# A change to a kernel

A Trainium2 kernel in Tile for eight cores. Each change is traced through the code before it is run; then its result is given, and at the end why.

## The inputs

From the reference program:

~~~python
kernel_name = 'mk_recurrent_d2_jaxref_r8_7eacc9'
~~~

The reference program's inputs, by name, type and shape, before any split over the cores:

~~~text
L0_attn_x: bfloat16 [4, 512, 128]
L0_attn_Wq: bfloat16 [128, 128]
L0_attn_Wk: bfloat16 [128, 128]
L0_attn_Wv: bfloat16 [128, 128]
L0_attn_Wo: bfloat16 [128, 128]
L0_attn_bo: bfloat16 [128]
L0_attn_wk_comp: bfloat16 [16]
L0_attn_wv_comp: bfloat16 [16]
L0_attn_pe: bfloat16 [16, 128]
L0_attn_Wg: bfloat16 [128, 3]
L0_attn_bg: bfloat16 [3]
L0_ffn_W1: bfloat16 [8, 128, 512]
L0_ffn_b1: bfloat16 [8, 512]
L0_ffn_W2: bfloat16 [8, 512, 128]
L0_ffn_b2: bfloat16 [8, 128]
L0_ffn_Wr: bfloat16 [128, 8]
L0_ffn_br: bfloat16 [8]
L1_attn_ln_w: bfloat16 [128]
L1_attn_ln_b: bfloat16 [128]
L1_attn_W_qkv: bfloat16 [128, 384]
L1_attn_b_qkv: bfloat16 [384]
L1_attn_W_proj: bfloat16 [128, 128]
L1_attn_b_proj: bfloat16 [128]
L1_ffn_gate_w: bfloat16 [128, 8]
L1_ffn_gate_b: bfloat16 [8]
L1_ffn_w1: bfloat16 [8, 128, 512]
L1_ffn_b1: bfloat16 [8, 512]
L1_ffn_w2: bfloat16 [8, 512, 128]
L1_ffn_b2: bfloat16 [8, 128]
~~~

## The kernel

This version passes the check below. Parts that the changes do not touch are left out, as marked.

~~~python
import contextlib
import functools
import ml_dtypes
import numpy as np
import concourse.bass as bass
import concourse.tile as tile
from concourse import mybir
from concourse.libnrt import (
    PhysicalAddress,
    get_dma_mask_from_physical,
    logical_to_physical_core_id,
)
F32 = mybir.dt.float32
BF = mybir.dt.bfloat16
U32 = mybir.dt.uint32
AF = mybir.ActivationFunctionType
ALU = mybir.AluOpType
AX = mybir.AxisListType
BIG = 1.0e30
SCALE = float(1.0 / np.sqrt(8.0))
EPS = 1e-5
GROUPS = [list(range(8))]
ACT_SET = 6
def input_shard_spec():
    return {"L0_attn_x": (("core_a", "core_b"), None, None)}
def _bf(a):
    return np.ascontiguousarray(a.astype(ml_dtypes.bfloat16))
@functools.cache
def _tables():
# ... lines 30 to 33 left out
    for half in range(2):
        pos = np.concatenate([(1 - half) * 256 + np.arange(256), half * 256 + np.arange(256)])
        ang = pos[:, None].astype(np.float32) * inv[None, :]
        C, S = np.cos(ang), np.sin(ang)
        cs.append(np.concatenate([C.T[f_of_d], S.T[f_of_d]], axis=1))
        r = np.arange(32)[:, None]
        mk = np.zeros((32, 8, 96), np.float32)
        kk = np.arange(64)[None, :]
        n = np.arange(32)[None, :]
        for j in range(8):
            ok = (kk <= r + 32) & (kk > r)
# ... lines 45 to 49 left out
        mask.append(np.tile(mk.reshape(32, 768), (4, 1)))
        stab.append(half * 256 + 32 * np.arange(8)[None, :] + (d % 32)[:, None])
    ang = np.arange(512)[:, None].astype(np.float32) * inv[None, :]
    trig = np.concatenate([np.cos(ang), np.sin(ang)], axis=1).reshape(4, 128, 8).transpose(1, 0, 2)
    ident = np.eye(128, dtype=np.float32)
# ... lines 55 to 58 left out
    A = np.zeros((128, 4, 112), np.float32)
    for i in range(4):
        for j in range(4):
            A[32 * i + 3 * j + 0, j, 0:64] = 1
            A[32 * i + 3 * j + 1, j, 64:96] = 1
            A[32 * i + 3 * j + 2, j, 96:112] = 1
    c4 = np.arange(4)[None, :]
    hm = (((d % 32) // 8)[:, None] == c4).astype(np.float32)
    em = ((d % 32)[:, None] == (8 * c4 + 8) % 32).astype(np.float32)
    fm = (f_of_d[:, None] == c4).astype(np.float32)
    ind = ((d // 16)[:, None] == np.arange(8)[None, :]).astype(np.float32)
    ind16 = (d[:, None] == (d % 16)[None, :]).astype(np.float32)
    com_a = np.concatenate([ident, ind16, hm, fm, ind, trig.reshape(128, 32)], axis=1)
    com_b = np.concatenate([rep, A.reshape(128, 448)], axis=1)
    cneg = np.tile((-1e-30 * (np.arange(8) + 1))[None, :], (128, 1))
    iota8 = np.tile(np.arange(8)[None, :], (128, 1))
    kk16 = np.tile((np.arange(16) % 8)[None, :], (128, 1))
# ... lines 76 to 78 left out
def _ranks(arm):
    base = arm.logical - arm.logical % 8
    phys = [logical_to_physical_core_id(base + q, arm.node_id_4, trn_type="TRN2") for q in range(8)]
    return arm.logical % 8, phys
def _target(arm, rank):
    me, phys = _ranks(arm)
    pa = PhysicalAddress.from_phys(phys[rank], node_id=arm.node_id_4)
    return dict(
        pid=pa.pnc,
        routing_id=pa.rid,
        dma_engine_mask=get_dma_mask_from_physical(int(arm) % 128, phys[rank]),
    )
def kernel(tc, ins, outs):
    nc = tc.nc
    out = outs[0]
    v, sc, g, te = nc.vector, nc.scalar, nc.gpsimd, nc.tensor
# ... lines 95 to 103 left out
    with sb_cm as sb:
        cnt = [0]
        pools = {}
        def T(shape, dt=BF, name=None):
            cnt[0] += 1
            return sb.tile(list(shape), dt, name=f"{name or 't'}_{cnt[0]}")
        def psum(tag):
            def alloc(shape, dt=F32):
                cnt[0] += 1
                return pools[tag].tile(list(shape), dt, name=f"{tag}_{cnt[0]}", tag=tag)
            return alloc
        PS, PF, ACC = psum("ps"), psum("pf"), psum("acc")
        EP, RP, OX, FB = psum("ep"), psum("rp"), psum("ox"), psum("ff")
        def mm(o, l, r, start, stop, chk=False):
            return te.matmul(o, l, r, start=start, stop=stop, skip_group_check=not chk)
# ... lines 119 to 122 left out
        sc.dma_start(out=com[:], in_=t_com_a[:, :])
# ... lines 124 to 142 left out
        cneg, iota8, kk16 = hf[:, 0:8], hf[:, 8:16], hf[:, 16:32]
        hm32, em32, id8, spos = hf[:, 32:36], hf[:, 36:40], hf[:, 40:48], hf[:, 48:56]
        sc.dma_start(out=W3[:, 256:384], in_=ins["L0_attn_Wv"][:, :])
        W1s, W2s = [], []
        for L in range(2):
            W1s.append(T([128, 8, 512], BF, f"w1_{L}"))
            W2s.append(T([128, 8, 4, 128], BF, f"w2_{L}"))
        def load_w(L, n1, n2):
            for hh in range(2):
                es = slice(4 * hh, 4 * hh + 4)
                nc.sync.dma_start(out=W1s[L][:, es, :], in_=ins[n1][es, :, :].rearrange("e p h -> p e h"))
            for hh in range(2):
                es = slice(4 * hh, 4 * hh + 4)
                nc.sync.dma_start(
                    out=W2s[L][:, es, :, :], in_=ins[n2][es, :, :].rearrange("e (p c) d -> p e c d", c=4)
                )
# ... lines 159 to 161 left out
        v.memset(pe[:], 0.0)
        rowb = T([128, 400], BF, "rowb")
        v.memset(rowb[:], 0.0)
        b1t = T([128, 8, 4], BF, "b1t")
        b1p = T([128, 512], BF, "b1p")
# ... lines 167 to 171 left out
        g.dma_start(out=Wgr[:, 3:11], in_=ins["L0_ffn_Wr"][:, :])
        g.dma_start(out=rowb[0:1, 0:3], in_=ins["L0_attn_bg"][:].unsqueeze(0))
        g.dma_start(out=rowb[0:1, 3:11], in_=ins["L0_ffn_br"][:].unsqueeze(0))
        g.dma_start(out=pe[0:16, :], in_=ins["L0_attn_pe"][:, :])
        g.dma_start(out=b1p[0:8, :], in_=ins["L0_ffn_b1"][:, :])
# ... lines 177 to 189 left out
        g.dma_start(out=b2pad[0:8, :], in_=ins["L0_ffn_b2"][:, :])
        g.dma_start(out=rowb[0:1, 16:144], in_=ins["L0_attn_bo"][:].unsqueeze(0))
        Wo = T([128, 128], BF, "Wo")
        nc.sync.dma_start(out=Wo[:], in_=ins["L0_attn_Wo"][:, :])
        xo = T([128, 2, 128], BF, "xo")
        nc.sync.dma_start(
            out=xo[:],
            in_=x_in[0, bass.ds(half * 256, 256), :].rearrange("(t p) d -> p t d", p=128),
        )
        Wqkv = T([128, 384], BF, "Wqkv")
        nc.sync.dma_start(out=Wqkv[:], in_=ins["L1_attn_W_qkv"][:, :])
        load_w(1, "L1_ffn_w1", "L1_ffn_w2")
        Wp = T([128, 128], BF, "Wp")
        nc.sync.dma_start(out=Wp[:], in_=ins["L1_attn_W_proj"][:, :])
        lnwb = T([128, 2], BF, "lnwb")
        bqk = T([128, 2], BF, "bqk")
        bv = T([1, 128], BF, "bv")
        gw = T([128, 8], BF, "gw")
        gb = T([128, 8], BF, "gb")
# ... lines 209 to 229 left out
        every = nc.dram_tensor("gathered", [1792, 128], BF)
# ... lines 231 to 236 left out
        def rsqrt(var, rows, scale=1.0, bias=EPS, sgn=-0.5, name="rs"):
            l = T([128, rows], F32, name + "l")
            bt = T([128, 1], F32, name + "b")
            v.memset(bt[:], bias)
            sc.activation(l[:], var, AF.Ln, scale=scale, bias=bt[:])
            r = T([128, rows], F32, name)
            sc.activation(r[:], l[:], AF.Exp, scale=sgn)
            return r, l
# ... lines 245 to 249 left out
        Wl = T([128, 384], BF, "Wl")
        bcol = T([128, 2], F32, "bcol")
        bqm = T([128, 4], F32, "bqm")
        x1 = T([128, 2, 128], F32, "x1")
        xnT = T([128, 512], BF, "xnT")
        def l0():
            mv = T([128, 4, 2], F32, "mv")
            xn = T([128, 4, 128], BF, "xn")
            for t in range(4):
                st6 = T([128, 6], F32, "st6")
                v.bn_stats(st6[:], xr[:, t, :])
                v.bn_aggr(mv[:, t, :], st6[:])
            rstd, _ = rsqrt(mv[:, :, 1], 4, name="rstd0")
            v.tensor_scalar(w3sp[:, :, 0], w3p[:, :, 1], -1.0, None, ALU.mult)
            v.tensor_copy(w3sp[:, :, 1], w3p[:, :, 0])
            wcx = PS([128, 2])
            mm(wcx[:], ind16, wkv[:], True, True)
            wblk = T([128, 2, 8], F32, "wblk")
# ... lines 268 to 277 left out
            RT = T([128, 4, 72], BF, "RT")
# ... lines 279 to 283 left out
            )
            xTp = PS([128, 512], BF)
            for t in range(4):
                te.transpose(xTp[:, 128 * t : 128 * t + 128], xn[:, t, :], ident)
            v.tensor_copy(RT[:, :, 64:72], wblk[:, 1, :].unsqueeze(1).to_broadcast([128, 4, 8]))
            Gp = PS([128, 4, 80])
            for t in range(4):
                mm(Gp[:, t, 0:72], xn[:, t, :], RT[:, t, :], True, True)
            Gq = PF([128, 8])
            for t in range(4):
                mm(Gq[:], xn[:, t, :], trig[:, t, :], t == 0, t == 3)
            v.tensor_copy(xnT[:, 256:512], xTp[:, bass.ds(half * 256, 256)])
            v.tensor_copy(xnT[:, 0:256], xTp[:, bass.ds((1 - half) * 256, 256)])
            G = T([128, 8, 4, 8], BF, "G")
            sc.activation(G[:], Gp[:, :, 0:64].rearrange("p t (f b) -> p f t b", f=8), AF.Copy)
            Gqs = T([128, 8], BF, "Gqs")
            sc.activation(Gqs[:], Gq[:], AF.Copy)
            sc.activation(xcs[:, 64:96].rearrange("p (t b) -> p t b", t=4), Gp[:, :, 64:72], AF.Copy)
            qp = PS([128, 2, 256])
            mm(qp[:, 0, :], W3[:, 0:128], xnT[:, 256:512], True, True)
            mm(qp[:, 1, :], W3s[:, 0:128], xnT[:, 256:512], True, True)
            pec = PF([128, 1])
            mm(pec[:], pe[:], wkv[:, 0:1], True, True)
            pecs = T([128, 1], F32, "pecs")
# ... lines 308 to 314 left out
            mm(Uq[:], W3s[:, 0:128], Gqs[:, 4:8], False, True)
            lgp = PF([128, 2, 11])
            for t in range(2):
                mm(lgp[:, t, :], xnT[:, 256 + 128 * t : 384 + 128 * t], Wgr[:], True, False)
                mm(lgp[:, t, :], onerow, rowb[:, 0:11], False, True)
            kp = PS([128, 512])
            mm(kp[:], W3[:, 128:256], xnT[:], True, True)
            kp2 = PS([128, 512])
            mm(kp2[:], W3s[:, 128:256], xnT[:], True, True)
            kps = T([128, 2, 512], BF, "kps")
            sc.activation(kps[:, 0, :], kp[:], AF.Copy)
            sc.activation(kps[:, 1, :], kp2[:], AF.Copy)
            lgs = T([128, 2, 11], F32, "lgs")
            sc.activation(lgs[:], lgp[:], AF.Copy)
            Um = T([128, 4, 32], F32, "Um")
            v.tensor_tensor(Um[:], Up[:], fm.unsqueeze(2).to_broadcast([128, 4, 32]), ALU.mult)
# ... lines 331 to 336 left out
            kcs = T([128, 48], BF, "kcs")
            v.tensor_scalar(kcs[:, 0:32], ckf[:], pecs[:], None, ALU.add)
            qsb = T([128, 1], BF, "qsb")
            v.tensor_copy(qsb[:], qsum[:])
# ... lines 341 to 353 left out
            qT = T([128, 256], BF, "qT")
            v.tensor_tensor(qT[:], q12[:, 0, :], q12[:, 1, :], ALU.add)
            qk_s = T([128, 2, 512], BF, "k12")
            pos = T([128, 2, 8], F32, "pos")
            v.scalar_tensor_tensor(
# ... lines 359 to 362 left out
                ALU.mult,
                ALU.add,
            )
            v.tensor_tensor(qk_s[:, 0, :], kps[:, 0, :], Ct, ALU.mult)
            v.tensor_tensor(qk_s[:, 1, :], kps[:, 1, :], St, ALU.mult)
            kT = T([128, 512], BF, "kT")
            v.tensor_tensor(kT[:], qk_s[:, 0, :], qk_s[:, 1, :], ALU.add)
            kall = T([128, 8, 112], BF, "kall")
            hT = T([128, 8, 4, 256], BF, "hT0")
# ... lines 372 to 377 left out
            for i in range(2):
                idx = g.value_load(ix8[0:1, i : i + 1], min_val=0, max_val=31)
                cols.append((idx * 16 + (1 - half) * 256) % 512)
            g.tensor_scalar(qbd[:, :, 3, :], qv, hm32[:, 3:4], None, ALU.mult)
            for i in range(2):
                g.tensor_copy(
# ... lines 384 to 388 left out
            g.tensor_copy(b1f[:], b1t[:])
            g.dma_start(out=lnwb[:, 0:1], in_=ins["L1_attn_ln_w"][:].unsqueeze(1))
            g.dma_start(out=lnwb[:, 1:2], in_=ins["L1_attn_ln_b"][:].unsqueeze(1))
            g.dma_start(out=bqk[:], in_=ins["L1_attn_b_qkv"][0:256].rearrange("(k p) -> p k", p=128))
            g.dma_start(out=bv[:], in_=ins["L1_attn_b_qkv"][256:384].unsqueeze(0))
            g.dma_start(out=gw[:], in_=ins["L1_ffn_gate_w"][:, :])
            g.dma_start(out=gb[:], in_=ins["L1_ffn_gate_b"][:].partition_broadcast(128))
# ... lines 396 to 398 left out
            g.dma_start(out=b2o[32:40, :], in_=ins["L1_ffn_b2"][:, :])
            g.dma_start(out=rowb[0:1, 144:272], in_=ins["L1_attn_b_proj"][:].unsqueeze(0))
            g.memset(V1[:, :, :, 8:9], 1.0)
            g.memset(negm1[:], 0.0)
            g.memset(wpad[:], 0.0)
            def ups(*chunks, on="A", pool=None):
                for ch in chunks:
                    e, c2 = divmod(ch, 2)
                    hp = (pool or PF)([128, 2, 256])
                    fold = ch < 8
                    for k in range(2):
# ... lines 410 to 420 left out
                    for k in range(2):
# ... lines 422 to 424 left out
                        else:
                            v.tensor_scalar(ho[:, k, :], hp[:, k, :], bias, 0.0, ALU.add, ALU.max)
            sc.activation(kall[:, :, 64:96], kcs[:, 0:32].unsqueeze(1).to_broadcast([128, 8, 32]), AF.Copy)
            ups(0, 1)
            for c in range(1, 3):
                sc.activation(qbd[:, :, c, :], qv, AF.Copy, scale=hm32[:, c : c + 1])
            v.tensor_tensor(
                msk2[:, :, 96:112],
# ... lines 433 to 437 left out
            v.tensor_copy(kall[:, :, 32:64], kT[:, 256:512].rearrange("p (j k) -> p j k", j=8))
            v.tensor_scalar(qbd[:, :, 0, :], qv, hm32[:, 0:1], None, ALU.mult)
            rw32 = T([128, 2, 8], F32, "rw32")
            def down(t, eh, pool, on="D"):
                yp = pool([128, 4, 128])
                for k in range(4):
                    e = 4 * eh + k
                    for c in range(4):
                        mm(
                            yp[:, k, :],
                            hT[:, e, c, 128 * t : 128 * t + 128],
                            w2a[:, e, c, :],
                            c == 0,
                            c == 3,
                        )
                es = slice(4 * eh, 4 * eh + 4)
                if on == "A":
                    for k in range(4):
                        e = 4 * eh + k
                        sc.activation(ys0[:, t, e, :], yp[:, k, :], AF.Copy, scale=rw32[:, t, e : e + 1])
                    return
                v.tensor_tensor(
                    ys0[:, t, es, :],
                    yp[:],
                    rwp[:, t, es].unsqueeze(2).to_broadcast([128, 4, 128]),
                    ALU.mult,
                )
            def vproj0(hh):
                vp = ACC([64, 4, 128])
                for k in range(4):
                    j = 4 * hh + k
                    mm(vp[:, k, :], xnT[:, 224 + 32 * j : 288 + 32 * j], W3[:, 256:384], True, True)
                sc.activation(
                    Vw[:, 4 * hh : 4 * hh + 4, :, 0:8],
                    vp[:].rearrange("p j (h d) -> p j h d", h=16),
                    AF.Copy,
                )
            R4 = [T([128, 4, 4, 7], F32, "R") for _ in range(2)]
            G4 = [slice(32 * i, 32 * i + 32) for i in range(4)]
            rps = {}
            def rows(t):
                rps[t] = [PS([128, 4, 112]) for _ in range(4)]
                for i, P in enumerate(G4):
                    mm(rps[t][i][:], rep[P, :], msk2[P, 4 * t : 4 * t + 4, :], True, False)
# ... lines 482 to 491 left out
            def rmax(t, i):
                v.tensor_reduce(
                    R4[t][:, i, :, :],
                    rps[t][i][:].rearrange("p j (s k) -> p j s k", k=16),
                    AX.X,
                    ALU.max,
                )
            def mneg(t):
                R = R4[t]
                M3 = T([128, 4, 4, 3], F32, "M3")
                v.tensor_reduce(M3[:, :, :, 0:1], R[:, :, :, 0:4], AX.X, ALU.max)
                v.tensor_reduce(M3[:, :, :, 1:2], R[:, :, :, 4:6], AX.X, ALU.max)
                v.tensor_copy(M3[:, :, :, 2:3], R[:, :, :, 6:7])
                v.tensor_scalar(
                    negm0[t][:, :, 0:12],
                    M3[:].rearrange("p i j s -> p i (j s)"),
                    -0.1 * BIG,
                    -1.0,
                    ALU.max,
                    ALU.mult,
                )
            def ntr(t):
                nTp = ACC([128, 128], BF)
                te.transpose(nTp[:], negm0[t][:].rearrange("p i r -> p (i r)"), ident)
                return nTp
            def ncopy(nTp):
                nT = T([128, 128], BF, "nT")
                v.tensor_copy(nT[:], nTp[:])
                return nT
            def l0_sc(t, nT, rws):
                tps = {i: PS([112, 4, 128]) for i in rws}
                for k in range(4):
                    j = 4 * t + k
                    for i in rws:
                        mm(tps[i][:, k, :], Aseg[G4[i], k, :], nT[G4[i], :], k == 0, False)
                    for i in rws:
                        mm(tps[i][:, k, :], msk2[G4[i], j, :], rep[G4[i], :], False, False)
                    for i in rws:
                        mm(
                            tps[i][:, k, :],
                            kall[G4[i], j, :],
                            qbd[G4[i], j].rearrange("p c q -> p (c q)"),
                            False,
                            k == 3,
                        )
                return tps
            PTs0 = [T([112, 4, 4, 4, 32], BF, "PT") for _ in range(2)]
            def l0_exp(t, tps):
                for i in tps:
                    sc.activation(
                        PTs0[t][:, i, :, :, :].rearrange("p c j q -> p j c q"),
                        tps[i][:].rearrange("p j (c q) -> p j c q", c=4),
                        AF.Exp,
                        scale=SCALE,
                    )
            def l0_pv(t, PT):
                ow = ACC([128, 16, 9])
                ocs = PS([128, 16, 18])
                for i in range(4):
                    for c in range(4):
                        h = 4 * i + c
                        for k in range(4):
                            te.matmul(
                                ow[32 * k : 32 * k + 32, h, :],
                                PT[0:64, i, c, k, :],
                                Vw[:, 4 * t + k, h, :],
                                start=True,
                                stop=True,
                                skip_group_check=True,
                                tile_position=(0, 32 * k),
                            )
                for i in range(4):
                    for c in range(4):
                        h = 4 * i + c
                        te.matmul(
                            ocs[:, h, :],
                            PT[64:112, i, c, :, :].rearrange("p k q -> p (k q)"),
                            Vcs[64:112, h, :],
                            start=True,
                            stop=True,
                            skip_group_check=True,
                            tile_position=(64, 0),
                        )
                return ow, ocs
            oT = T([128, 256], BF, "oT")
            def l0_norm(t, ow, ocs):
                den = T([128, 3, 16], F32, "den")
                ocv = ocs[:].rearrange("p h (s k) -> p s h k", s=2)
                v.tensor_scalar(den[:, 0:2, :], ocv[:, :, :, 8], 1e-30, None, ALU.max)
                v.tensor_scalar(den[:, 2, :], ow[:, :, 8], 1e-30, None, ALU.max)
                v.reciprocal(den[:], den[:])
                v.tensor_tensor(
                    den[:], den[:], gat[:, t, :].unsqueeze(2).to_broadcast([128, 3, 16]), ALU.mult
                )
                o3 = T([128, 3, 16, 8], BF, "o3")
                v.tensor_tensor(
                    o3[:, 0:2],
                    ocv[:, :, :, 0:8],
                    den[:, 0:2].unsqueeze(3).to_broadcast([128, 2, 16, 8]),
                    ALU.mult,
                )
                v.tensor_tensor(
                    o3[:, 2], ow[:, :, 0:8], den[:, 2].unsqueeze(2).to_broadcast([128, 16, 8]), ALU.mult
                )
                return o3
            def l0_add(o3):
                o01 = T([128, 128], BF, "o01")
                fl = o3[:].rearrange("p s h d -> p s (h d)")
                v.tensor_tensor(o01[:], fl[:, 0], fl[:, 1], ALU.add)
                v.tensor_tensor(o01[:], o01[:], fl[:, 2], ALU.add)
                return o01
            def l0_tr(t, o01):
                oTp = PS([128, 128], BF)
                te.transpose(oTp[:], o01[:], ident)
                v.tensor_copy(oT[:, 128 * t : 128 * t + 128], oTp[:])
            def l0_proj(t):
                s0 = PS([128, 128])
                mm(s0[:], onerow, rowb[:, 16:144], True, False)
                mm(s0[:], oT[:, 128 * t : 128 * t + 128], Wo[:], False, True)
                return s0
            ups(2, pool=ACC)
            sr = T([128, 2, 8], F32, "sr")
            v.tensor_tensor(sr[:], lgs[:, :, 3:11], cneg.unsqueeze(1).to_broadcast([128, 2, 8]), ALU.max)
            glg = T([128, 2, 3], F32, "glg")
            v.tensor_copy(glg[:], lgs[:, :, 0:3])
            m8 = T([128, 2, 8], F32, "m8")
            for t in range(2):
                v.max(m8[:, t, :], sr[:, t, :])
            gmx = T([128, 2], F32, "gmx")
            v.reduce_max(gmx[:], glg[:], axis=AX.X)
            rd = T([128, 2, 8], F32, "rd")
            v.tensor_tensor(rd[:], sr[:], m8[:, :, 0:1].to_broadcast([128, 2, 8]), ALU.subtract)
            v.tensor_tensor(glg[:], glg[:], gmx[:].unsqueeze(2).to_broadcast([128, 2, 3]), ALU.subtract)
            rmask = T([128, 2, 8], F32, "rmask")
            v.tensor_tensor(rmask[:], sr[:], m8[:, :, 1:2].to_broadcast([128, 2, 8]), ALU.is_ge)
            rows(0)
            for i in range(4):
                rmax(0, i)
            rex = T([128, 2, 8], F32, "rex")
            sc.activation(rex[:], rd[:], AF.Exp)
            gex = T([128, 2, 3], F32, "gex")
            sc.activation(gex[:], glg[:], AF.Exp)
            vcp = ACC([128, 128])
            mm(vcp[:], xcs[:], W3[:, 256:384], True, False)
            mm(vcp[:], wvp[:], pe[:], False, True)
            sc.activation(Vcs[64:96, :, 0:8], vcp[64:96, :].rearrange("p (h d) -> p h d", h=16), AF.Copy)
            sc.activation(Vcs[96:112, :, 9:17], vcp[96:112, :].rearrange("p (h d) -> p h d", h=16), AF.Copy)
            vproj0(0)
            vproj0(1)
            ups(3, 4, 5)
            mneg(0)
            v.tensor_tensor(rex[:], rex[:], rmask[:], ALU.mult)
            gsm = T([128, 2], F32, "gsm")
            v.reduce_sum(gsm[:], gex[:], axis=AX.X)
            rows(1)
            nTp0 = ntr(0)
            rmax(1, 0)
            nT0 = ncopy(nTp0)
            for i in range(1, 4):
                rmax(1, i)
            ups(6, 7, 8, 9)
            mneg(1)
            rsum = T([128, 2], F32, "rsum")
            v.reduce_sum(rsum[:], rex[:], axis=AX.X)
            v.reciprocal(gsm[:], gsm[:])
            v.reciprocal(rsum[:], rsum[:])
            gat = T([128, 2, 3], F32, "gat")
            v.tensor_tensor(gat[:], gex[:], gsm[:].unsqueeze(2).to_broadcast([128, 2, 3]), ALU.mult)
            v.tensor_tensor(
                rwp[:, :, 0:8], rex[:], rsum[:].unsqueeze(2).to_broadcast([128, 2, 8]), ALU.mult
            )
            v.tensor_tensor(rw32[:], rex[:], rsum[:].unsqueeze(2).to_broadcast([128, 2, 8]), ALU.mult)
            down(0, 0, ACC)
            nTp1 = ntr(1)
            ups(10)
            ups(11, on="D")
            l0_exp(0, l0_sc(0, nT0, range(4)))
            nT1 = ncopy(nTp1)
            rwTp = ACC([128, 256], BF)
            for t in range(2):
                te.transpose(rwTp[:, 128 * t : 128 * t + 128], rwp[:, t, :], ident)
            rwT = T([128, 256], BF, "rwT")
            v.tensor_copy(rwT[:], rwTp[:])
            ups(12, 13, on="D")
            keep = ACC([128, 512])
            for _ in range(2):
                mm(keep[:], ident, xnT[:], True, True)
            l0_exp(1, l0_sc(1, nT1, (0, 1)))
            ups(14, on="D")
            mm(keep[:], ident, xnT[:], True, True)
            l0_exp(1, l0_sc(1, nT1, (2, 3)))
            ups(15, on="D")
            oo0 = l0_pv(0, PTs0[0])
            o3_0 = l0_norm(0, *oo0)
            down(1, 0, PF, "A")
            o01_0 = l0_add(o3_0)
            down(0, 1, PF, "A")
            bp = PS([128, 132])
            for k in range(2):
                mm(bp[:, k : k + 1], Wqkv[:, 128 * k : 128 * k + 128], lnwb[:, 1:2], True, True)
            mm(bp[0:1, 4:132], lnwb[:, 1:2], Wqkv[:, 256:384], True, True)
            v.tensor_tensor(bcol[:], bp[:, 0:2], bqk[:], ALU.add)
            v.tensor_scalar(bqm[:], hm32, bcol[:, 0:1], None, ALU.mult)
            v.tensor_tensor(rowb[0:1, 272:400], bp[0:1, 4:132], bv[:], ALU.add)
            oo1 = l0_pv(1, PTs0[1])
            o3_1 = l0_norm(1, *oo1)
            down(1, 1, PF, "A")
            l0_tr(0, o01_0)
            o01_1 = l0_add(o3_1)
            lnw32 = T([128, 1], F32, "lnw32")
            g.tensor_copy(lnw32[:], lnwb[:, 0:1])
            g.tensor_scalar(Wl[:], Wqkv[:], lnw32[:], None, ALU.mult)
            y0 = [ACC([128, 128]) for _ in range(2)]
            def y0_terms(t, e0):
                for e in range(e0, e0 + 4):
                    mm(y0[t][:], ident, ys0[:, t, e, :], False, e == 7)
            e1 = T([128, 2, 128], F32, "g0e")
            yc = T([128, 2, 128], F32, "g0y")
            pr = T([128, 2, 128], F32, "g0p")
            def clampy(t):
                v.tensor_scalar(yc[:, t, :], y0[t][:], -40.0, None, ALU.max)
            def sg(t, k):
                e = e1[:, t, :]
                if k == 0:
                    sc.activation(e, yc[:, t, :], AF.Exp, scale=-1.0)
                elif k == 1:
                    sc.activation(e, e, AF.Ln, bias=1.0)
                else:
                    sc.activation(e, e, AF.Exp, scale=-1.0)
            for t in range(2):
                mm(y0[t][:], rwT[:, 128 * t : 128 * t + 128], b2pad[:], True, False)
            y0_terms(0, 0)
            y0_terms(0, 4)
            y0_terms(1, 0)
            s0_0 = l0_proj(0)
            clampy(0)
            sg(0, 0)
            l0_tr(1, o01_1)
            y0_terms(1, 4)
            s0_1 = l0_proj(1)
            ysb = T([128, 2, 128], F32, "g0s")
            clampy(1)
            sg(0, 1)
            sg(1, 0)
            sg(0, 2)
            sg(1, 1)
            sg(1, 2)
            for t, s0 in ((0, s0_0), (1, s0_1)):
                v.tensor_copy(ysb[:, t, :], y0[t][:])
                v.tensor_tensor(pr[:, t, :], ysb[:, t, :], s0[:], ALU.mult)
            for t in range(2):
                v.tensor_tensor(pr[:, t, :], pr[:, t, :], e1[:, t, :], ALU.mult)
                v.tensor_tensor(x1[:, t, :], pr[:, t, :], xo[:, t, :], ALU.add)
        def l1():
            mv1 = T([128, 2, 2], F32, "mv1")
            for t in range(2):
                st6 = T([128, 6], F32, "st6b")
                v.bn_stats(st6[:], x1[:, t, :])
                v.bn_aggr(mv1[:, t, :], st6[:])
            rs, lrs = rsqrt(mv1[:, :, 1], 2, scale=1.0 + EPS, bias=EPS * EPS, name="rs1")
            rstd1, _ = rsqrt(mv1[:, :, 1], 2, name="rstd1")
            irs = T([128, 2], F32, "irs")
            sc.activation(irs[:], lrs[:], AF.Exp, scale=0.5)
            ir2 = T([128, 2], F32, "ir2")
            zn = T([128, 2, 128], BF, "zn")
            z = T([128, 2, 128], F32, "z")
            for t in range(2):
                v.tensor_scalar(zn[:, t, :], x1[:, t, :], mv1[:, t, 0:1], rs[:, t : t + 1], ALU.subtract, ALU.mult)
            v.tensor_tensor(ir2[:], irs[:], rstd1[:], ALU.mult)
            zTp = RP([128, 256], BF)
            for t in range(2):
                te.transpose(zTp[:, 128 * t : 128 * t + 128], zn[:, t, :], ident)
            zT = T([128, 256], BF, "zT")
            v.tensor_copy(zT[:], zTp[:])
            for t in range(2):
                g.tensor_scalar(z[:, t, :], x1[:, t, :], mv1[:, t, 0:1], rstd1[:, t : t + 1], ALU.subtract, ALU.mult)
            for arm in tc.SwitchCoreId([mybir.EngineType.Pool], n=256):
                me, _ = _ranks(arm)
                cc.remote_dma(zoth[:], zT[:], remote_sem=cc.sems[0], **_target(arm, me ^ 1))
                cc.wait_inc(cc.sems[0], 16, acquire=[zoth[:]])
            lp = RP([128, 2, 8])
            for t in range(2):
                mm(lp[:, t, :], zT[:, 128 * t : 128 * t + 128], gw[:], True, True)
            qp1 = FB([128, 256])
            mm(qp1[:], Wl[:, 0:128], zT[:], True, True)
            qb1 = T([128, 4, 256], BF, "qb1")
            def qmask(c):
                sc.activation(
                    qb1[:, c, :], qp1[:], AF.Identity, bias=bqm[:, c : c + 1], scale=hm32[:, c : c + 1]
                )
            k1 = T([128, 512], BF, "k1")
            k1x = T([128, 4, 512], BF, "k1x")
            def kproj(src, o):
                kp_ = (RP if o else EP)([128, 256])
                mm(kp_[:], Wl[:, 128:256], src, True, True)
                sc.activation(k1[:, 256 * o : 256 * o + 256], kp_[:], AF.Identity, bias=bcol[:, 1:2])
                ks = slice(256 * o, 256 * o + 256)
                for c in range(4):
                    g.tensor_scalar(
                        k1x[:, c, ks], k1[:, ks], hm32[:, c : c + 1], em32[:, c : c + 1], ALU.mult, ALU.add
                    )
            def vproj(src, o):
                vp_ = EP([128, 2, 128])
                for t in range(2):
                    mm(vp_[:, t, :], src[:, 128 * t : 128 * t + 128], Wl[:, 256:384], True, False)
                    mm(vp_[:, t, :], onerow, rowb[:, 272:400], False, True)
                return vp_
            def vproj_ev(vp_, o):
                sc.activation(
                    V1[:, 2 * o : 2 * o + 2, :, 0:8], vp_[:].rearrange("p t (h d) -> p t h d", h=16), AF.Copy
                )
            lg = T([128, 2, 8], F32, "lg")
            for t in range(2):
                v.scalar_tensor_tensor(lg[:, t, :], lp[:, t, :], ir2[:, t : t + 1], gb[:], ALU.mult, ALU.add)
            n8 = T([128, 2, 8], F32, "n8")
            i8 = T([128, 2, 8], U32, "i8")
            for t in range(2):
                v.max(n8[:, t, :], lg[:, t, :])
                v.max_index(i8[:, t, :], n8[:, t, :], lg[:, t, :])
            ld = T([128, 2, 8], F32, "ld")
            v.tensor_tensor(ld[:], lg[:], n8[:, :, 0:1].to_broadcast([128, 2, 8]), ALU.subtract)
            qmask(0)
            kproj(zT[:], 0)
            lex = T([128, 2, 8], F32, "lex")
            sc.activation(lex[:], ld[:], AF.Exp)
            d2 = T([128, 2], F32, "d2")
            v.tensor_tensor(d2[:], n8[:, :, 1], n8[:, :, 0], ALU.subtract)
            p2 = T([128, 2], F32, "p2")
            sc.activation(p2[:], d2[:], AF.Exp)
            lsum = T([128, 2], F32, "lsum")
            v.reduce_sum(lsum[:], lex[:], axis=AX.X)
            v.reciprocal(lsum[:], lsum[:])
            i2f = T([128, 2, 2], F32, "i2f")
            v.tensor_copy(i2f[:], i8[:, :, 0:2])
            dif = T([128, 2], F32, "dif")
            v.scalar_tensor_tensor(dif[:], p2[:], 0.0, i2f[:, :, 1], ALU.is_gt, ALU.mult)
            v.tensor_tensor(dif[:], dif[:], i2f[:, :, 0], ALU.max)
            v.tensor_tensor(lsum[:], lsum[:], ir2[:], ALU.mult)
            oh = wpad[:, :, 32:40]
            v.tensor_tensor(
                oh,
                iota8.unsqueeze(1).to_broadcast([128, 2, 8]),
                dif[:].unsqueeze(2).to_broadcast([128, 2, 8]),
                ALU.is_equal,
            )
            v.tensor_tensor(lex[:], lex[:], lsum[:].unsqueeze(2).to_broadcast([128, 2, 8]), ALU.mult)
            v.tensor_tensor(wpad[:, :, 0:8], lex[:], oh, ALU.mult)
            vproj_ev(vproj(zT[:], 0), 0)
            ox = OX([128, 512])
            for _ in range(4):
                mm(ox[:], ident, xnT[:], True, True)
            qmask(1)
            qmask(2)
            kproj(zoth[:], 1)
            vp1 = vproj(zoth[:], 1)
            wTp = RP([128, 256], BF)
            for t in range(2):
                te.transpose(wTp[:, 128 * t : 128 * t + 128], wpad[:, t, :], ident)
            wT = T([128, 256], BF, "wT")
            sc.activation(wT[:], wTp[:], AF.Copy)
            v.tensor_scalar(qb1[:, 3, :], qp1[:], hm32[:, 3:4], bqm[:, 3:4], ALU.mult, ALU.add)
            trq = ox[:, 288:416]
            os_ = [ox[:, 144 * t : 144 * t + 144].rearrange("p (h k) -> p h k", h=16) for t in range(2)]
            res = T([128, 2, 128], BF, "res")
            w1, w2 = W1s[1], W2s[1]
            w1v1 = w1[:].rearrange("p e (q c) -> p e q c", c=4)
            b1ov = b1o[:].rearrange("p (q c) -> p q c", c=4)
            hT1 = T([128, 4, 256], BF, "hT1")
            ys = T([128, 2, 8, 128], BF, "ys")
            us = [(t, c) for t in range(2) for c in range(4)]
            rps, qxs, PTs1, hps, ysr = {}, {}, {}, {}, {}
            def R(u, i):
                t, c = us[u]
                P = slice(32 * i, 32 * i + 32)
                rps[u, i] = RP([128, 512])[:]
                mm(rps[u, i], qb1[P, c, 128 * t : 128 * t + 128], k1[P, :], True, True)
            def r(u, i):
                t, c = us[u]
                row = (8 * c + 8) % 32
                with nc.allow_low_precision(reason="softmax shift"):
                    v.tensor_reduce(negm1[:, t, c, i, row : row + 1], rps[u, i], AX.X, ALU.max, negate=True)
            def TR(u):
                t, c = us[u]
                mm(trq, negm1[:, t, c].rearrange("p i r -> p (i r)"), ident, True, True)
            def QX(u):
                t, c = us[u]
                qx = T([128, 128], BF, "qx")
                v.tensor_tensor(qx[:], trq, qb1[:, c, 128 * t : 128 * t + 128], ALU.add)
                qxs[u] = qx
            def E(u, k):
                t, c = us[u]
                if k == 0:
                    PTs1[u] = T([128, 4, 4, 128], BF, "PT1")
                PT, qx = PTs1[u], qxs[u]
                for i in (2 * k, 2 * k + 1):
                    tp = EP([128, 512])
                    P = slice(32 * i, 32 * i + 32)
                    for kt in range(4):
                        ks = slice(128 * kt, 128 * kt + 128)
                        mm(tp[:, ks], k1x[P, c, ks], qx[P, :], kt == 0, kt == 3)
                    sc.activation(
                        PT[:, i, :, :], tp[:].rearrange("p (a q) -> p a q", a=4), AF.Exp, scale=SCALE
                    )
            def V(u, i0=0, i1=4):
                t, c = us[u]
                for i in range(i0, i1):
                    h = 4 * i + c
                    for kt in range(4):
                        mm(os_[t][:, h, :], PTs1[u][:, i, kt, :], V1[:, kt, h, :], kt == 0, kt == 3)
            def up(n):
                c2, k, part = n // 4, (n // 2) % 2, n % 2
                c = 2 * c2 + k
                if n % 4 == 0:
                    hps[0] = FB([128, 2, 256])
                hp = hps[0]
                for e in range(4 * part, 4 * part + 4):
                    mm(hp[:, k, :], w1v1[:, e, :, c], xe1[:, e, :], e == 0 and k == 0, False)
                if part:
                    mm(hp[:, k, :], b1ov[:, :, c], wT[:], False, True)
                if n % 4 == 3:
                    sc.activation(hT1[:, 2 * c2 : 2 * c2 + 2, :], hp[:], AF.Relu)
            def down(n):
                t, e, part = (n // 2) % 2, 4 * (n // 4), n % 2
                if part == 0:
                    ysr[0] = FB([128, 4, 128])
                yp = ysr[0]
                for c in range(2 * part, 2 * part + 2):
                    mm(yp[:], hT1[:, c, 128 * t : 128 * t + 128], w2[:, e : e + 4, c, :], c == 0, c == 3)
                if part:
                    yr = T([128, 4, 128], BF, "ysr")
                    sc.activation(yr[:], yp[:], AF.Copy)
                    g.tensor_tensor(
                        ys[:, t, e : e + 4, :],
                        yr[:],
                        oh[:, t, e : e + 4].unsqueeze(2).to_broadcast([128, 4, 128]),
                        ALU.mult,
                    )
                    if n < 6:
                        g.tensor_tensor(
                            ys[:, t, e : e + 2, :], ys[:, t, e : e + 2, :], ys[:, t, e + 2 : e + 4, :], ALU.add
                        )
                        g.tensor_tensor(ys[:, t, e, :], ys[:, t, e, :], ys[:, t, e + 1, :], ALU.add)
            def ysum(y1, part):
                if part == 0:
                    for t in range(2):
                        mm(y1[:, t, :], wT[:, 128 * t : 128 * t + 128], b2o[:], t == 0, False)
                    terms = [(0, 0), (1, 0), (0, 4)]
                else:
                    terms = [(1, e) for e in range(4, 8)]
                for t, e in terms:
                    mm(y1[:, t, :], ident, ys[:, t, e, :], False, e == (4, 7)[t])
            def out_norm(t):
                o = os_[t]
                rc = T([128, 16], F32, "rc")
                v.reciprocal(rc[:], o[:, :, 8])
                on = T([128, 128], BF, "on")
                v.tensor_tensor(
                    on[:].rearrange("p (h d) -> p h d", h=16),
                    o[:, :, 0:8],
                    rc[:].unsqueeze(2).to_broadcast([128, 16, 8]),
                    ALU.mult,
                )
                return on
            def out_tr(on):
                oTp = RP([128, 128], BF)
                te.transpose(oTp[:], on[:], ident)
                oT1 = T([128, 128], BF, "oT1")
                v.tensor_copy(oT1[:], oTp[:])
                return oT1
            def out_bias():
                sp = RP([128, 128])
                mm(sp[:], onerow, rowb[:, 144:272], True, False)
                return sp
            def out_proj(sp, oT1):
                mm(sp[:], oT1[:], Wp[:], False, True)
            def send():
                for arm in tc.SwitchCoreId([mybir.EngineType.Pool], n=256):
                    me, phys = _ranks(arm)
                    if me != 0:
                        dst = every[256 * (me - 1) : 256 * me, :].rearrange("(t p) d -> p t d", p=128)
                        cc.remote_dma(dst, res[:], remote_sem=cc.sems[1], **_target(arm, 0))
                    else:
                        n_in = sum(
                            get_dma_mask_from_physical(phys[q], phys[0]).bit_count() for q in range(1, 8)
                        )
                        cc.wait_inc(cc.sems[1], n_in, acquire=[every[:, :]])
            xe1 = T([128, 8, 256], BF, "xe1")
            wb = T([128, 8, 256], BF, "wb")
            def bcast(e0, n, bp_):
                for k in range(n):
                    e = e0 + k
                    mm(bp_[:, k, :], ident[:, e : e + 1].to_broadcast([128, 128]), wT[:], True, True)
                sc.activation(wb[:, e0 : e0 + n, :], bp_, AF.Copy)
            def xmul(e, n, eng):
                eng.tensor_tensor(
                    xe1[:, e : e + n, :],
                    wb[:, e : e + n, :],
                    zT[:].unsqueeze(1).to_broadcast([128, n, 256]),
                    ALU.mult,
                )
# ... lines 992 to 1007 left out
            xmul(2, 2, g)
            e1 = T([128, 2, 128], F32, "g1e")
            yc = T([128, 2, 128], F32, "g1y")
            g1 = T([128, 2, 128], F32, "g1g")
            ups = [functools.partial(up, n) for n in range(8)]
            dns = [functools.partial(down, n) for n in range(8)]
            none = lambda: None
            F = {
                2: (ups[2], ups[3], none),
# ... lines 1017 to 1075 left out
            w0 = T([128, 128], F32, "w0")
            v.tensor_tensor(w0[:], z[:, 0, :], sp0[:], ALU.add)
            V(6)
            sp1 = out_bias()
            ysum(y1, 1)
            v.tensor_scalar(yc[:], y1[:], -40.0, None, ALU.max)
            v.tensor_tensor(w0[:], w0[:], y1[:, 0, :], ALU.mult)
            sc.activation(e1[:], yc[:], AF.Exp, scale=-1.0)
            sc.activation(e1[:], e1[:], AF.Ln, bias=1.0)
            sc.activation(e1[:], e1[:], AF.Exp, scale=-1.0)
            V(7)
            on1 = out_norm(1)
            out_proj(sp1, out_tr(on1))
            v.tensor_tensor(g1[:, 1, :], e1[:, 1, :], y1[:, 1, :], ALU.mult)
            g.tensor_tensor(w0[:], w0[:], e1[:, 0, :], ALU.mult)
            g.tensor_tensor(res[:, 0, :], w0[:], x1[:, 0, :], ALU.add)
            s1 = T([128, 128], F32, "s1")
            v.tensor_tensor(s1[:], z[:, 1, :], sp1[:], ALU.add)
            v.tensor_tensor(s1[:], s1[:], g1[:, 1, :], ALU.mult)
            v.tensor_tensor(res[:, 1, :], s1[:], x1[:, 1, :], ALU.add)
            send()
            return res
        E3 = {mybir.EngineType.PE, mybir.EngineType.Activation, mybir.EngineType.DVE}
        def scoped(spec, body, engines):
            with contextlib.ExitStack() as st:
                for tag, bufs in spec:
                    pools[tag] = st.enter_context(tc.psum_pool(name=tag, bufs=bufs))
                with tc.manual_schedule(engines=engines):
                    return body()
        scoped((("ps", 4), ("pf", 2), ("acc", 2)), l0, E3 | {mybir.EngineType.Pool})
        res = scoped((("ep", 3), ("rp", 3), ("ox", 1), ("ff", 1)), l1, E3)
        cc_cm.__exit__(None, None, None)
        of = out[:, :, :].rearrange("b s d -> (b s) d")
        with tc.If(pid == 0):
            nc.sync.dma_start(out=of[256:2048, :], in_=every[:, :])
        sc.dma_start(out=of[0:256, :].rearrange("(t p) d -> p t d", p=128), in_=res[:])
~~~

## The check

Each version is built for the chip and then run in the instruction-level simulator with its race detector on. The run must end, and the outputs must be finite and agree with the reference within bounds. A version can fail by a data race, a semaphore race, a deadlock, NaN or inf, wrong values, a read of memory that it has not written, or a refusal by the build. The simulator fills memory that was never written with NaN and refuses most reads of bytes that still belong to an earlier tile. Tile gives a tile its slot at its first write; tiles of one tag take their slots in the order in which the code first writes them, while other ready work may be reordered; a deadlock over slots is found when the kernel is built.

## Change 1, to the kernel above

~~~diff
--- before.py
+++ after.py
@@ -686,18 +686,13 @@
             down(1, 0, PF, "A")
             o01_0 = l0_add(o3_0)
             down(0, 1, PF, "A")
-            bp = PS([128, 132])
-            for k in range(2):
-                mm(bp[:, k : k + 1], Wqkv[:, 128 * k : 128 * k + 128], lnwb[:, 1:2], True, True)
-            mm(bp[0:1, 4:132], lnwb[:, 1:2], Wqkv[:, 256:384], True, True)
-            v.tensor_tensor(bcol[:], bp[:, 0:2], bqk[:], ALU.add)
-            v.tensor_scalar(bqm[:], hm32, bcol[:, 0:1], None, ALU.mult)
-            v.tensor_tensor(rowb[0:1, 272:400], bp[0:1, 4:132], bv[:], ALU.add)
             oo1 = l0_pv(1, PTs0[1])
             o3_1 = l0_norm(1, *oo1)
             down(1, 1, PF, "A")
             l0_tr(0, o01_0)
-            o01_1 = l0_add(o3_1)
+            o01_1 = T([128, 128], BF, "o01")
+            o3f = o3_1[:].rearrange("p s h d -> p s (h d)")
+            v.tensor_tensor(o01_1[:], o3f[:, 0], o3f[:, 1], ALU.add)
             lnw32 = T([128, 1], F32, "lnw32")
             g.tensor_copy(lnw32[:], lnwb[:, 0:1])
             g.tensor_scalar(Wl[:], Wqkv[:], lnw32[:], None, ALU.mult)
@@ -718,36 +713,53 @@
                     sc.activation(e, e, AF.Ln, bias=1.0)
                 else:
                     sc.activation(e, e, AF.Exp, scale=-1.0)
-            for t in range(2):
+            def y0_bias(t):
                 mm(y0[t][:], rwT[:, 128 * t : 128 * t + 128], b2pad[:], True, False)
+            y0_bias(0)
             y0_terms(0, 0)
             y0_terms(0, 4)
-            y0_terms(1, 0)
-            s0_0 = l0_proj(0)
             clampy(0)
             sg(0, 0)
+            v.tensor_tensor(o01_1[:], o01_1[:], o3f[:, 2], ALU.add)
+            s0_0 = l0_proj(0)
+            y0_bias(1)
+            y0_terms(1, 0)
             l0_tr(1, o01_1)
             y0_terms(1, 4)
             s0_1 = l0_proj(1)
+            bp = PF([128, 132])
+            for k in range(2):
+                mm(bp[:, k : k + 1], Wqkv[:, 128 * k : 128 * k + 128], lnwb[:, 1:2], True, True)
+            mm(bp[0:1, 4:132], lnwb[:, 1:2], Wqkv[:, 256:384], True, True)
             ysb = T([128, 2, 128], F32, "g0s")
+            sg(0, 1)
+            v.tensor_copy(ysb[:, 0, :], y0[0][:])
             clampy(1)
-            sg(0, 1)
+            sg(0, 2)
             sg(1, 0)
-            sg(0, 2)
+            v.tensor_tensor(pr[:, 0, :], ysb[:, 0, :], s0_0[:], ALU.mult)
             sg(1, 1)
+            v.tensor_copy(ysb[:, 1, :], y0[1][:])
+            v.tensor_tensor(pr[:, 0, :], pr[:, 0, :], e1[:, 0, :], ALU.mult)
             sg(1, 2)
-            for t, s0 in ((0, s0_0), (1, s0_1)):
-                v.tensor_copy(ysb[:, t, :], y0[t][:])
-                v.tensor_tensor(pr[:, t, :], ysb[:, t, :], s0[:], ALU.mult)
-            for t in range(2):
-                v.tensor_tensor(pr[:, t, :], pr[:, t, :], e1[:, t, :], ALU.mult)
-                v.tensor_tensor(x1[:, t, :], pr[:, t, :], xo[:, t, :], ALU.add)
+            v.tensor_tensor(pr[:, 1, :], ysb[:, 1, :], s0_1[:], ALU.mult)
+            v.tensor_tensor(x1[:, 0, :], pr[:, 0, :], xo[:, 0, :], ALU.add)
+            v.tensor_tensor(pr[:, 1, :], pr[:, 1, :], e1[:, 1, :], ALU.mult)
+            pr0.append(pr)
+            bps = T([128, 132], F32, "bps")
+            sc.activation(bps[:], bp[:], AF.Copy)
+            g.tensor_tensor(bcol[:], bps[:, 0:2], bqk[:], ALU.add)
+            g.tensor_scalar(bqm[:], hm32, bcol[:, 0:1], None, ALU.mult)
+            g.tensor_tensor(rowb[0:1, 272:400], bps[0:1, 4:132], bv[:], ALU.add)
+        pr0 = []
         def l1():
             mv1 = T([128, 2, 2], F32, "mv1")
-            for t in range(2):
-                st6 = T([128, 6], F32, "st6b")
-                v.bn_stats(st6[:], x1[:, t, :])
-                v.bn_aggr(mv1[:, t, :], st6[:])
+            st6 = [T([128, 6], F32, "st6b") for _ in range(2)]
+            v.bn_stats(st6[0][:], x1[:, 0, :])
+            v.tensor_tensor(x1[:, 1, :], pr0[0][:, 1, :], xo[:, 1, :], ALU.add)
+            v.bn_aggr(mv1[:, 0, :], st6[0][:])
+            v.bn_stats(st6[1][:], x1[:, 1, :])
+            v.bn_aggr(mv1[:, 1, :], st6[1][:])
             rs, lrs = rsqrt(mv1[:, :, 1], 2, scale=1.0 + EPS, bias=EPS * EPS, name="rs1")
             rstd1, _ = rsqrt(mv1[:, :, 1], 2, name="rstd1")
             irs = T([128, 2], F32, "irs")
~~~

### Trace

1. Hunks in order.
 - Hunk 1a: the `bp` block goes from the middle of `l0`, that is one PS tile [128,132], three matmuls and three DVE ops writing `bcol`, `bqm`, `rowb[0:1, 272:400]`.
 - Hunk 1b: `l0_add(o3_1)` is opened up; only its first add stays there, into a fresh `o01_1`.
 - Hunk 2a: the `y0` bias loop becomes `y0_bias(t)`; `y0_bias(1)` comes after `l0_proj(0)` (ACC, PS).
 - Hunk 2b: the second add into `o01_1` follows `clampy(0)`.
 - Hunk 2c: `bp` returns as a PF tile after `l0_proj(1)`.
 - Hunk 2d: the `sg`, `ysb`, `pr`, `x1` tail is interleaved; `x1[:, 1, :]` is no longer written in `l0`.
 - Hunk 2e: new `bps` F32 [128,132], an ACT copy from `bp`, then three Pool ops for `bcol`, `bqm`, `rowb`.
 - Hunk 2f: `pr0` carries `pr` into `l1`, which does the second `x1` add between the two `bn_stats`.

2. PS slots, four buffers. Does removing a PS tile leave a cycle? The late first writes are now: `l0_sc(1, nT1, (2, 3))` two tiles, `ocs` of t=0, `ocs` of t=1, `oTp` of t=0, `s0_0`, `oTp` of t=1, `s0_1`. `oTp` of t=1 is four after `ocs` of t=0, whose last reader is in `l0_norm(0, *oo0)`. `s0_1` is four after `ocs` of t=1, whose last reader is in `l0_norm(1, *oo1)`. Both readers come before `clampy(0)` on the DVE. `s0_0` and `s0_1` stay live to the `pr` multiplies, and no later PS tile in `l0` waits for them. No cycle here.

3. ACC slots, two buffers. The order is `keep`, `ow` of t=0, `ow` of t=1, `y0[0]`, `y0[1]`. `y0[0]` needs `ow` of t=0, freed in `l0_norm(0)`; `y0[1]`, now first written by `y0_bias(1)`, needs `ow` of t=1, freed in `l0_norm(1)`. The list `[ACC(...) for _ in range(2)]` still gets its first writes in index order, 0 then 1.

4. PF slots, two buffers. The preceding PF tiles are `down(1, 0, PF, "A")`, `down(0, 1, PF, "A")`, `down(1, 1, PF, "A")`, then `bp`. `bp` takes the slot of `down(0, 1)`, released by its four ACT copies, all ahead of `sg(0, 0)` on ACT. The bank is thus obtainable, and 132 fp32 is 528 bytes of 2048. It previously held a whole [128,4,128] tile.

5. PE against DVE. `l0_tr(1, o01_1)` needs the second add, which stands after `clampy(0)`. `clampy(0)` needs `y0_terms(0, 4)`, whose `e == 7` is the stop. On PE that call precedes `l0_proj(0)`, `y0_bias(1)`, `y0_terms(1, 0)` and `l0_tr(1)`. `l0_proj(0)` needs `oT[:, 0:128]`, copied by `l0_tr(0)` before the first add into `o01_1`. Every edge points backward, so PE and DVE do not wait on each other.

6. Is `y0` data right after the split? `y0_bias(1)` starts with `True` in its own bank, then `y0_terms(1, 0)` and `y0_terms(1, 4)` accumulate with `False`. The two `y0` tiles have separate banks, so a start on one cannot clear bits of the other. The result is the same sum.

7. The `o01_1` adds: o3f[0]+o3f[1], then +o3f[2], before `l0_tr(1)`. This equals `l0_add`, with the same BF intermediate. `o3f` is a view of `o3_1`, an SBUF tile with its own name.

8. Tail arithmetic for t=0: `sg(0,0)`, `sg(0,1)`, `sg(0,2)` precede the multiply by `e1[:, 0, :]`; `ysb[:, 0]` is copied before `pr[:, 0]`; `x1[:, 0]` follows. For t=1: `pr[:, 1]` gets `ysb*s0_1`, then `e1` after `sg(1, 2)`. The add of `xo[:, 1, :]` runs in `l1` before `v.bn_stats(st6[1][:], x1[:, 1, :])`. `pr0 = []` runs before `scoped(...)` calls `l0`, so `pr0[0]` exists in `l1`. Values agree.

9. Operand legality of the new Pool ops: `bps`, `bqk`, `hm32`, `bcol`, `bv` and `rowb` are SBUF tiles or views, and no PSUM operand reaches Pool. The ACT copy takes `bp` from PSUM, and the Trainium skill's PSUM page gives ScalarE PSUM reads. `bps` adds 528 bytes per partition, which is small.

10. Who writes every byte that `sc.activation(bps[:], bp[:], AF.Copy)` reads? It reads [128,132] whole. The writes are `bp[:, k : k + 1]` for k=0 and k=1, so columns 0 and 1 on 128 partitions; and `bp[0:1, 4:132]`, columns 4 to 131 on partition 0 alone. Columns 2 and 3 have no writer on any partition. Columns 4 to 131 on partitions 1 to 127 have none either.

11. Could the M=1 matmul cover those partitions? Its stationary operand is `lnwb[:, 1:2]`, one column, so one output partition. The Trainium skill's PSUM page says that on inactive partitions of a written quadrant the bit is set and the data untouched; a `start` clears bits, not data. So partitions 1 to 127 still hold the earlier tile's data, here that of `down(0, 1)` by step 4. No memset touches `bp`.

12. Did the removed code read those bytes? It read only `bp[:, 0:2]` and `bp[0:1, 4:132]`, exactly the written regions. The Pool ops also use only those parts of `bps`, so the values would not reach an output. The ACT read itself still covers 2 + 127·128 + 127·2 kinds of unwritten position; recounted: columns 2 and 3 give 256 elements, and partitions 1 to 127 of columns 4 to 131 give 16256.

13. Consumers of the late `bcol`, `bqm` and `rowb`: `kproj`, `qmask`, `vproj` and the DVE `tensor_scalar` into `qb1[:, 3, :]` in `l1` read them after the Pool writes in program order, and tracked dependencies order them.

14. Forecast: slots, order and arithmetic close. The one fault is the whole-tile copy of `bp`, met on every schedule, since no instruction writes 16512 of its elements and the slot last belonged to another tile. The simulator should refuse that read before any number is compared.

Verdict before the run: it reads memory that it has not written, or goes out of bounds (chance of passing: 4 in 100).

### Result

The version read memory that it had not written, or went out of bounds.

~~~text
concourse.bass_interp.WorkerFailure: Worker process crashed during simulation: 1 (exit code 1), 2 (exit code 1), 3 (exit code 1), 4 (exit code 1), 5 (exit code 1), 6 (exit code 1), 7 (exit code 1), 8 (exit code 1)
Worker 1 raised RuntimeError: Attempt to read data for psum tensor pf_180_1021 (id: 66) accessed memory that's potentially conflicting with
- pf_163_846 (line 113, id: 56)
(The other workers' errors are in this exception's `raised`, and on stderr.)
~~~

## Trying a fix

Step 10 found it, and steps 11 and 12 completed it. Counting the allocations, `pf_180` is `bp` and `pf_163` is the tile of `down(0, 1, PF, "A")`, whose slot step 4 gives to `bp`. Line 113 belongs to the older tile. The copy must take only the written regions.

~~~diff
--- before.py
+++ after.py
@@ -748,5 +748,6 @@
             pr0.append(pr)
             bps = T([128, 132], F32, "bps")
-            sc.activation(bps[:], bp[:], AF.Copy)
+            sc.activation(bps[:, 0:2], bp[:, 0:2], AF.Copy)
+            sc.activation(bps[0:1, 4:132], bp[0:1, 4:132], AF.Copy)
             g.tensor_tensor(bcol[:], bps[:, 0:2], bqk[:], ALU.add)
             g.tensor_scalar(bqm[:], hm32, bcol[:, 0:1], None, ALU.mult)
~~~

The two copies read exactly what the three matmuls write, and the Pool ops read exactly what the copies write, so no old or unwritten byte is touched. No tile is added and the PF order stays. One more ACT instruction waits only on the `bp` matmuls, earlier in PE order. What remains is a fault in the interleaved tail or the Pool ops that the refused read hid; the trace finds none. Chance of passing: 90 in 100.

The patched version passed the check.

The pass confirms that the refused read of `bp` is gone and that, in the simulator, no other fault of the moved lines was hidden behind it; the patched version was not run on a chip. The patch cures the fault at its source: the stale elements are no longer read. It adds no ordering against another engine, gives up no part of the change but the single whole-tile copy, and no other printed place needs mending.

## Why change 1 failed

The rule that decides the case is the checker's, stated in the section on the check: it refuses most reads of bytes that still belong to an earlier tile, and here it refuses the ACT copy's, whether or not the values are used later. Before the change, the DVE operations read only the written slices directly from `bp`, so no instruction reached the rest of the tile.

On a chip the extra elements would be stale data: the PSUM page says that a `first_mm` clears bits, not data. The Pool operations use only `bps[:, 0:2]` and `bps[0:1, 4:132]`, so the stale copies reach no output: only the checker objects. Not run on a chip.

The trace in hindsight. The forecast before the first run was right. Step 10 decided it, with step 11 excluding cover by the one-column matmul and step 4 naming the slot's earlier tile.

The patched version keeps the changed slots, order and tail arithmetic, so the result of its check settles the doubts closed in steps 2 to 8 for the simulator.

To carry over. When operations that read slices of a PSUM tile are replaced by one copy of the whole tile to SBUF, compare the copy's extent, partitions and columns, with the union of what the matmuls wrote.
